# A change to a kernel

A Trainium2 kernel in raw Bass. Each change is traced through the code before it is run; then its result is given, and at the end why.

## The inputs

The reference program's inputs, by name, type and shape:

~~~text
x: float32 [8, 128, 512]
itok_B_0_23: int32 [8]
condB_coeffs: float32 [8]
L0_cond_W: float32 [512, 512]
L0_cond_b: float32 [512]
L0_cond_lora_As: float32 [32, 512, 16]
L0_cond_lora_Bs: float32 [32, 16, 512]
L0_attn_Wq: float32 [512, 4096]
L0_attn_Wk: float32 [512, 1024]
L0_attn_Wv: float32 [512, 1024]
L0_attn_Wo: float32 [4096, 512]
L0_attn_bo: float32 [512]
L0_ffn_gate_w: float32 [513, 3]
L0_ffn_gate_b: float32 [3]
L0_ffn_w1: float32 [3, 512, 512]
L0_ffn_b1: float32 [3, 512]
L0_ffn_w2: float32 [3, 512, 512]
L0_ffn_b2: float32 [3, 512]
~~~

## The kernel

This version passes the check below. Parts that the changes do not touch are left out, as marked.

~~~python
from contextlib import ExitStack
import concourse.bass as bass
from concourse import mybir
ALU = mybir.AluOpType
ACT = mybir.ActivationFunctionType
F32 = mybir.dt.float32
F32R = mybir.dt.float32r
I32 = mybir.dt.int32
AX_X = mybir.AxisListType.X
P = 128
B = 8
C = 512
KT = C // P
NG = 8
REP = 4
R = 16
LORA_SCALE = 2.0
NE = 3
VISION = int(P * 0.3)
ITEMS = NG * B
WA = C + 2 * P
HEADS = REP + 1
MASKED = -1e30
# ... lines 24 to 34 stand in the diff
    with eng.Fori(LOOP_FROM // UNROLL, LOOP_TO // UNROLL, 1) as i:
        for u in range(UNROLL):
            step(i * UNROLL + u, u)
    for n in range(LOOP_TO, STEPS):
        step(n, n % UNROLL)
def adaln_attention_moe(nc, x, itok, coeffs, W, bias, lora_As, lora_Bs, Wq, Wk, Wv, Wo, bo,
                        gate_w, gate_b, w1, b1, w2, b2,
                        c_cos, c_sin, c_mask, c_ident, c_lora, c_mean, c_first, out):
    with ExitStack() as ctx:
        place = [16512]
        def sb(name, cols, dt=F32, at=None):
            start = place[0] if at is None else at
            if at is None:
                place[0] += (cols * 4 + 31) // 32 * 32
            return nc.alloc_sbuf_tensor_at(name, [P, cols], dt, offset=start)
        acc = sb("acc", B * C)
        at_wa = place[0]
        wa_hi, wa_lo = sb("wa_hi", 8 * WA, F32R), sb("wa_lo", 8 * WA, F32R)
# ... lines 53 to 59 stand in the diff
        lora_pick = sb("lora_pick", B)
        mean_w = sb("mean_w", 2 * P)
        first_row = sb("first_row", P)
        gate_raw = sb("gate_raw", KT * 4)
        gate_hl = sb("gate_hl", KT * 8, F32R)
        gate_ratio, gate_bias = sb("gate_ratio", NE), sb("gate_bias", NE)
# ... lines 66 to 71 stand in the diff
        rot_c, rot_s = sb("rot_c", HEADS * P), sb("rot_s", HEADS * P)
        qk, qkT = sb("qk", HEADS * P), sb("qkT", HEADS * P)
        v_hi, v_lo = sb("v_hi", 4 * P, F32R), sb("v_lo", 4 * P, F32R)
        probs = sb("probs", C)
# ... lines 76 to 82 stand in the diff
        la_raw, la = sb("la_raw", B * KT * R), sb("la", B * KT * R)
        lb, bo_bc = sb("lb", C), sb("bo_bc", C)
        W_sb = sb("W_sb", KT * C, at=at_wa + 4 * 4 * WA)
# ... lines 86 to 92 stand in the diff
        def sb_late(name, cols, dt=F32):
# ... lines 94 to 113 stand in the diff
        s_wa_hi, s_wa_lo, s_wo_hi, s_wo_lo = sem("s_wa_hi"), sem("s_wa_lo"), sem("s_wo_hi"), sem("s_wo_lo")
        s_tr, s_tr_act, s_tr_dve = sem("s_tr"), sem("s_tr_act"), sem("s_tr_dve")
        s_u, s_uT, s_cond, s_hT, s_acc0 = sem("s_u"), sem("s_uT"), sem("s_cond"), sem("s_hT"), sem("s_acc0")
        s_prep0, s_gate = sem("s_prep0"), sem("s_gate")
# ... lines 118 to 124 stand in the diff
        s_x2, s_x4, s_lin, s_low, s_poly, s_abs = (sem("s_x2"), sem("s_x4"), sem("s_lin"), sem("s_low"),
                                                   sem("s_poly"), sem("s_abs"))
        s_h2T, s_h2_hi, s_h2_lo, s_logit = sem("s_h2T"), sem("s_h2_hi"), sem("s_h2_lo"), sem("s_logit")
        s_gmax, s_gexp, s_rank, s_pick, s_link = (sem("s_gmax"), sem("s_gexp"), sem("s_rank"),
                                                  sem("s_pick"), sem("s_link"))
        s_up, s_act, s_a_hi, s_a_lo, s_down, s_moe = (sem("s_up"), sem("s_act"), sem("s_a_hi"),
                                                      sem("s_a_lo"), sem("s_down"), sem("s_moe"))
        s_out = sem("s_out")
        s_link_pool = sem("s_link_pool")
        N_CONST = 13
        EXPERT0 = 4 * NG
        def load_a(eng, c, slot):
            reached(eng, s_wa_lo, c - 1)
            eng.sem_inc(s_issue, 1)
            to = raw_a[:, slot * WA:(slot + 1) * WA]
            if isinstance(c, int) and c >= EXPERT0:
                e, k = divmod(c - EXPERT0, KT)
                eng.dma_start(to[:, 0:C], w1[e, k * P:(k + 1) * P, :]).then_inc(s_raw_a[slot], 48)
                return
            rows, g = bass.ds((c & 3) * P, P), (c >> 2) & 7
            eng.dma_start(to[:, 0:C], Wq[rows, bass.ds(g * C, C)]).then_inc(s_raw_a[slot], 16)
            eng.dma_start(to[:, C:C + P], Wk[rows, bass.ds(g * P, P)]).then_inc(s_raw_a[slot], 16)
            eng.dma_start(to[:, C + P:WA], Wv[rows, bass.ds(g * P, P)]).then_inc(s_raw_a[slot], 16)
        def load_o(eng, c, slot):
            reached(eng, s_wo_lo, c - 1)
            eng.sem_inc(s_issue, 1)
            if isinstance(c, int) and c >= EXPERT0:
                e, k = divmod(c - EXPERT0, KT)
# ... lines 153 to 158 left out
        def split_a_hi(c, slot):
            n = a_cols(c)
            nc.scalar.wait_ge(s_raw_a[slot], 24 * (c - slot) + 48)
            nc.scalar.copy(wa_hi[:, bass.ds((c & 7) * WA, n)],
                           raw_a[:, slot * WA:slot * WA + n]).then_inc(s_wa_hi, 1)
        def split_o_hi(c, slot):
            nc.scalar.wait_ge(s_raw_o[slot], 8 * (c - slot) + 16)
            nc.scalar.copy(wo_hi[:, bass.ds((c & 7) * C, C)],
                           raw_o[:, slot * C:(slot + 1) * C]).then_inc(s_wo_hi, 1)
        def split_a_lo(c, slot):
            n = a_cols(c)
            nc.gpsimd.wait_ge(s_wa_hi, c + 1)
            at = bass.ds((c & 7) * WA, n)
            nc.gpsimd.tensor_tensor(wa_lo[:, at], raw_a[:, slot * WA:slot * WA + n],
                                    wa_hi[:, at].bitcast(F32), ALU.subtract).then_inc(s_wa_lo, 1)
        def split_o_lo(c, slot):
            nc.gpsimd.wait_ge(s_wo_hi, c + 1)
            at = bass.ds((c & 7) * C, C)
            nc.gpsimd.tensor_tensor(wo_lo[:, at], raw_o[:, slot * C:(slot + 1) * C],
                                    wo_hi[:, at].bitcast(F32), ALU.subtract).then_inc(s_wo_lo, 1)
        def chunk_a(n):
            return (n >> 1) + 4
        def chunk_o(n):
            return ((n - 3) >> 1) + 4
# ... lines 183 to 194 left out
        g_3 = lambda: vec(B * NE).rearrange("p (b e) -> p b e", e=NE)
# ... lines 196 to 200 left out
        g_ranks = vec(2 * B * NE)
        g_rank = g_ranks.rearrange("p (i b e) -> p i b e", i=2, e=NE)
        chosen_v = chosen[:].rearrange("p (b e) -> p b e", e=NE)
        def over_e(v):
            return v.unsqueeze(2).to_broadcast([P, B, NE])
        def over_b(v):
            return v.unsqueeze(1).to_broadcast([P, B, NE])
        block = ctx.enter_context(nc.Block())
        @block.sync
        def _(sp):
            half = B // 2 * C
            for i in range(2):
                sp.dma_start(acc[:, i * half:(i + 1) * half].rearrange("p (b c) -> p b c", c=C),
                             x[4 * i:4 * i + 4].rearrange("b t c -> t b c")).then_inc(s_x[i], 16)
            for r in range(B):
                slot = sp.value_load(itok.unsqueeze(0)[:, r:r + 1], min_val=0, max_val=lora_As.shape[0] - 1)
                sp.dma_start(la_raw[:, r * KT * R:(r + 1) * KT * R],
                             lora_As[bass.ds(slot, 1)].rearrange("a (p c) r -> p (a c r)", c=KT)).then_inc(s_lora, 16)
                sp.dma_start(lb[r * R:(r + 1) * R, :],
                             lora_Bs[bass.ds(slot, 1)].rearrange("a r o -> (a r) o")).then_inc(s_lora, 16)
            for c in range(4):
                load_a(sp, c, c % 2)
# ... lines 223 to 239 stand in the diff
        def _(act):
            act.dma_start(W_sb[:].rearrange("p (o i) -> p o i", o=KT),
                          W.rearrange("(o p) i -> p o i", p=P)).then_inc(s_W, 16)
            for to, src in (
                    (ident[:], c_ident), (coef[:], coeffs.partition_broadcast(P)),
                    (bias_rows[0:KT, :], bias.rearrange("(k p) -> k p", p=P)), (lora_pick[:], c_lora),
# ... lines 246 to 252 stand in the diff
                act.wait_ge(s_tr, j + 1)
                if j < 8:
                    act.copy(xT_v[:, :, j, :], bank(j).rearrange("p (k t) -> p k t", k=KT)).then_inc(s_tr_act, 1)
                else:
                    act.copy(WT[:, (j - 8) * C:(j - 7) * C], bank(j - 8)).then_inc(s_tr_act, 1)
            for c in range(4):
                split_a_hi(c, c % 2)
            for c in range(4):
                split_o_hi(c, c % 2)
            act.wait_ge(s_const, 16 * N_CONST)
            act.wait_ge(s_bias, 2)
            for j, (o, half) in enumerate(PIECES):
                act.wait_ge(s_cond, j + 1)
                act.activation(hT_v[:, 4 * half:4 * half + 4, o, :],
                               bank((2 + j) % 8).rearrange("p (b t) -> p b t", b=4),
                               ACT.Identity, bias=bias_col[:, o:o + 1]).then_inc(s_hT, 1)
            def stage_h(m, u):
                reached(act, s_qkv, m - 1)
                if isinstance(m, int) and m == 0:
# ... lines 272 to 274 left out
            def step(n, u):
                if live(n - 3):
                    act.wait_ge(s_PV, n - 2)
                    reached(act, s_Y, n - 3)
                    act.copy(oT_hi[:], bank(PV_BANK)).then_inc(s_oT_hi, 1)
                if live(n - 1):
                    act.wait_ge(s_T, n)
                    reached(act, s_S, n - 1)
                    act.copy(qkT[:, 0:C], bank(T_BANK))
# ... lines 284 to 291 stand in the diff
                    act.wait_ge(s_qkv, n + 1)
                    reached(act, s_PV, n - 3)
                    act.copy(v_hi[:, u * P:(u + 1) * P], bank(KV_BANK, P, 2 * P)).then_inc(s_v_hi, 1)
                if live(n - 2):
                    act.wait_ge(s_PT, n - 1)
                    reached(act, s_PV, n - 2)
# ... lines 298 to 326 stand in the diff
                func = (ACT.Tanh, ACT.Gelu, ACT.Silu)[e]
# ... lines 328 to 355 stand in the diff
            links = [0]
            def link(ins):
                links[0] += 1
# ... lines 359 to 368 stand in the diff
                    dve.tensor_copy(xT_v[:, :, j, :],
                                    bank(j).rearrange("p (k t) -> p k t", k=KT)).then_inc(s_tr_dve, 1)
                else:
                    dve.tensor_copy(WT[:, (j - 8) * C:(j - 7) * C], bank(j - 8)).then_inc(s_tr_dve, 1)
            dve.wait_ge(s_lora, 16 * 2 * B)
            dve.tensor_copy(la[:].rearrange("p (c b r) -> p c b r", c=KT, b=B), la_raw_v).then_inc(s_la, 1)
            for half in range(2):
                dve.wait_ge(s_u, half + 1)
                dve.tensor_tensor(u_T[:, half * C:(half + 1) * C].rearrange("p (b t) -> p b t", b=4),
                                  bank(half).rearrange("p (b t) -> p b t", b=4),
                                  lora_pick[:, 4 * half:4 * half + 4].unsqueeze(2).to_broadcast([P, 4, P]),
                                  ALU.mult).then_inc(s_uT, 1)
            dve.wait_ge(s_bias, 1)
            dve.tensor_copy(bias_col[:], bank(2, 0, KT + NE * KT)).then_inc(s_bias, 1)
# ... lines 383 to 385 left out
            link(dve.tensor_copy(gate_hl_v[:, :, 0, :], gate_v))
            dve.tensor_tensor(gate_hl_v[:, :, 1, :], gate_v, gate_hl_v[:, :, 0, :].bitcast(F32), ALU.subtract)
            def stage_h(m, u):
                dve.wait_ge(s_hs_hi, m + 1)
                dve.tensor_tensor(hs_lo[:, u % 2 * C:(u % 2 + 1) * C], hT[:, bass.ds((m & 7) * C, C)],
                                  hs_hi[:, u % 2 * C:(u % 2 + 1) * C].bitcast(F32), ALU.subtract).then_inc(s_hs_lo, 1)
            stage_h(0, 0)
            def step(n, u):
                if live(n - 4):
                    dve.wait_ge(s_Y, n - 3)
                    if isinstance(n, int) and n == 4:
                        dve.wait_ge(s_acc0, 1)
                    row = acc[:, bass.ds(((n - 4) & 7) * C, C)]
                    dve.tensor_tensor(row, bank(Y_BANK), row, ALU.add).then_inc(s_acc, 1)
                if live(n - 2):
                    q = u % 2
                    dve.wait_ge(s_exp, n - 1)
                    reached(dve, s_probs, n - 3)
                    dve.reciprocal(row_inv[:, q * REP:(q + 1) * REP], row_sum[:, q * REP:(q + 1) * REP]).then_inc(s_inv, 1)
                if live(n - 3):
                    dve.wait_ge(s_oT_hi, n - 2)
# ... lines 407 to 412 stand in the diff
                                      v_hi[:, u * P:(u + 1) * P].bitcast(F32), ALU.subtract).then_inc(s_v_lo, 1)
                    reached(dve, s_qk, n)
                    dve.tensor_tensor(rot_c[:], psum[:, 0:HEADS * P], cos_t[:], ALU.mult)
                    dve.tensor_tensor(rot_s[:].rearrange("p (m two) -> p m two", two=2), swap,
                                      sin_t[:].rearrange("p (m two) -> p m two", two=2), ALU.mult).then_inc(s_rot, 1)
                if live(n - 2):
                    dve.wait_ge(s_pT_hi, n - 1)
                    dve.tensor_tensor(pT_lo[:], bank(PT_BANK), pT_hi[:].bitcast(F32), ALU.subtract).then_inc(s_pT_lo, 1)
# ... lines 421 to 457 stand in the diff
                                  h2T_v[0][:, :, r, :].bitcast(F32), ALU.subtract).then_inc(s_h2_lo, 1)
# ... lines 459 to 466 stand in the diff
                logit = bank(PV_BANK, 0, 8 * B).rearrange("p (b s n) -> p b s n", b=B, s=2)
                link(dve.tensor_copy(g_log, logit[:, :, 0, 0:NE]))
                tt(g_log, logit[:, :, 1, 0:NE], g_log, ALU.add)
                link(dve.tensor_copy(g_stat, bank(Y_BANK, 0, 2 * B)))
                link(dve.tensor_scalar(g_vis, g_stat[:, B:2 * B], 1e-8, None, ALU.add))
                link(dve.reciprocal(g_vis, g_vis))
                tt(g_ratio, g_stat[:, 0:B], g_vis, ALU.mult)
                tt(g_t3, over_e(g_ratio), over_b(gate_ratio[:]), ALU.mult)
                tt(g_log, g_log, g_t3, ALU.add)
                tt(g_log, g_log, over_b(gate_bias[:]), ALU.add)
                link(dve.tensor_reduce(g_m, g_log, AX_X, ALU.max))
                dve.tensor_tensor(g_sub3, g_log, over_e(g_m), ALU.subtract).then_inc(s_gmax, 1)
                dve.wait_ge(s_gexp, 1)
                link(dve.tensor_reduce(g_den, g_exp3, AX_X, ALU.add))
                link(dve.reciprocal(g_den, g_den))
                tt(g_prob, g_exp3, over_e(g_den), ALU.mult)
                p0, p1, p2 = (g_prob[:, :, e] for e in range(NE))
# ... lines 484 to 486 left out
                link(dve.tensor_reduce(g_top, g_prob, AX_X, ALU.max))
# ... lines 488 to 491 left out
                for to, a in ((g_n01, g_a01), (g_n02, g_a02), (g_n12, g_a12)):
                    link(dve.tensor_scalar(to, a, -1.0, 1.0, ALU.mult, ALU.add))
                for e, (f0, f1, l0, l1) in enumerate(((g_a01, g_a02, g_n01, g_n02), (g_n01, g_a12, g_a01, g_n12),
                                                      (g_n02, g_n12, g_a02, g_a12))):
                    dve.tensor_tensor(g_rank[:, 0, :, e], f0, f1, ALU.mult)
                    link(dve.tensor_tensor(g_t3[:, :, e], l0, l1, ALU.mult))
                tt(g_t3, g_t3, g_rank[:, 0], ALU.add)
                dve.tensor_scalar(g_rank[:, 1], g_t3, -1.0, 1.0, ALU.mult, ALU.add).then_inc(s_rank, 1)
                tt(g_den, g_top, g_snd, ALU.add)
                link(dve.tensor_scalar(g_den, g_den, 1e-8, None, ALU.add))
                link(dve.reciprocal(g_den, g_den))
                tt(g_top, g_top, g_den, ALU.mult)
                tt(g_snd, g_snd, g_den, ALU.mult)
                dve.wait_ge(s_pick, 1)
                picked = bank(Y_BANK, 64, 64 + 2 * B * NE).rearrange("p (i b e) -> p i b e", i=2, e=NE)
                tt(g_t3, picked[:, 0], over_e(g_top), ALU.mult)
# ... lines 508 to 535 stand in the diff
                    add_bias(4 * i + t)
                    add_expert(4 * i + t)
                if i < 4:
                    for t in range(4):
                        expert_hi(4 * (i + 2) + t)
        @block.gpsimd
        def _(pool):
# ... lines 543 to 548 stand in the diff
            pool.wait_ge(s_tr, 8)
            acc_v = acc[:].rearrange("p (b c) -> p b c", b=B)
            pool.tensor_tensor(acc_v, acc_v, bo_bc[:].unsqueeze(1).to_broadcast([P, B, C]), ALU.add).then_inc(s_acc0, 1)
            for c in range(4):
                split_o_lo(c, c % 2)
            def step(n, u):
                if live(n - 2):
                    q = u % 2
                    pool.wait_ge(s_inv, n - 1)
# ... lines 558 to 564 stand in the diff
                if live(n):
# ... lines 566 to 600 stand in the diff
            def three(to, pairs, first=True, last=True):
                for i, (s_h, s_l, m_h, m_l) in enumerate(pairs):
                    pe.matmul(to, s_h, m_h, start=first and i == 0, stop=False)
                    pe.matmul(to, s_h, m_l, start=False, stop=False)
                    ins = pe.matmul(to, s_l, m_h, start=False, stop=last and i == len(pairs) - 1)
                return ins
            pe.wait_ge(s_const, 16 * N_CONST)
            for j in range(12):
# ... lines 609 to 614 left out
                for k in range(4):
                    src = x_v[:, j, k, :] if j < 8 else W_v[:, k, j - 8, :]
                    ins = pe.transpose(bank(j % 8, k * P, (k + 1) * P), src, ident[:])
                ins.then_inc(s_tr, 1)
# ... lines 619 to 622 left out
            for half in range(2):
                for k in range(KT):
                    ins = pe.matmul(bank(half), la[:, k * P:(k + 1) * P], xT[:, k * B * P + half * C:k * B * P + (half + 1) * C],
                                    start=(k == 0), stop=(k == KT - 1))
                ins.then_inc(s_u, 1)
            n_bias = KT + NE * KT
            pe.transpose(bank(2, 0, n_bias), bias_rows[0:n_bias, :], ident[0:n_bias, 0:n_bias]).then_inc(s_bias, 1)
            pe.wait_ge(s_bias, 2)
            for j, (o, half) in enumerate(PIECES):
                for k in range(KT):
                    pe.matmul(bank((2 + j) % 8), WT[:, k * C + o * P:k * C + (o + 1) * P],
                              xT[:, k * B * P + half * C:k * B * P + (half + 1) * C],
                              start=(k == 0), stop=False)
                pe.wait_ge(s_uT, 2 if j >= 6 else half + 1)
                pe.matmul(bank((2 + j) % 8), lb[:, o * P:(o + 1) * P], u_T[:, half * C:(half + 1) * C],
                          start=False, stop=True).then_inc(s_cond, 1)
            def transposes(m, u):
                pe.wait_ge(s_qk, m + 1)
                for r in range(HEADS):
                    to = bank(T_BANK, r * P, (r + 1) * P) if r < REP else bank(KV_BANK, KT_AT, KT_AT + P)
                    ins = pe.transpose(to, qk[:, r * P:(r + 1) * P], ident[:])
                ins.then_inc(s_T, 1)
            def project(n, u):
                pe.wait_ge(s_hs_lo, n + 1)
                pe.wait_ge(s_wa_lo, (n >> 3) * 4 + 4)
                q = u % 2 * C
                half = ((n >> 3) & 1) * (4 * WA)
                h = [(hs_hi[:, q + k * P:q + (k + 1) * P], hs_lo[:, q + k * P:q + (k + 1) * P]) for k in range(KT)]
                three(bank(Q_BANK), [(*h[k], wa_hi[:, bass.ds(half + k * WA, C)], wa_lo[:, bass.ds(half + k * WA, C)])
                                     for k in range(KT)])
                reached(pe, s_qkT, n)
                three(bank(KV_BANK, 0, 2 * P),
                      [(*h[k], wa_hi[:, bass.ds(half + k * WA + C, 2 * P)],
                        wa_lo[:, bass.ds(half + k * WA + C, 2 * P)]) for k in range(KT)]).then_inc(s_qkv, 1)
            def probs_transposes(m):
                pe.wait_ge(s_probs, m + 1)
                reached(pe, s_pT_lo, m)
                for r in range(REP):
                    ins = pe.transpose(bank(PT_BANK, r * P, (r + 1) * P), probs[:, r * P:(r + 1) * P], ident[:])
# ... lines 662 to 672 stand in the diff
                pe.wait_ge(s_wo_lo, (m >> 3) * 4 + 4)
                reached(pe, s_acc, m)
                half = ((m >> 3) & 1) * (4 * C)
                three(bank(Y_BANK), [(oT_hi[:, r * P:(r + 1) * P], oT_lo[:, r * P:(r + 1) * P],
                                      wo_hi[:, bass.ds(half + r * C, C)], wo_lo[:, bass.ds(half + r * C, C)])
                                     for r in range(REP)]).then_inc(s_Y, 1)
            def values(m, u):
                pe.wait_ge(s_pT_lo, m + 1)
                reached(pe, s_oT_lo, m)
                v = slice(u % 4 * P, (u % 4 + 1) * P)
                three(bank(PV_BANK), [(v_hi[:, v], v_lo[:, v], pT_hi[:], pT_lo[:])]).then_inc(s_PV, 1)
            def h2_transposes(r):
                h2 = h2_of(r)
                pe.wait_ge(s_poly, r + 1)
                reached(pe, s_h2_lo, r)
                for k in range(KT):
                    ins = pe.transpose(bank(H2_BANK, k * P, (k + 1) * P), h2[:, k * P:(k + 1) * P], ident[:])
                ins.then_inc(s_h2T, 1)
            def step(n, u):
# ... lines 692 to 696 left out
                    probs_transposes(n - 2)
                if live(n - 1):
                    scores(n - 1)
                if live(n - 3):
                    output(n - 3)
                if live(n - 2):
# ... lines 703 to 710 stand in the diff
                w = [(e % 2 * 4 + k) * WA + f * P for k in range(KT)]
                h = [k * B * P + half * C for k in range(KT)]
                three(bank(j % 2), [(wa_hi[:, w[k]:w[k] + P], wa_lo[:, w[k]:w[k] + P],
# ... lines 714 to 734 stand in the diff
                for k in range(KT):
                    at = slice(k * B * P + r * P, k * B * P + (r + 1) * P)
                    pe.matmul(to, h2T_hi[:, at], gate_hl[:, 8 * k:8 * k + 8], start=(k == 0), stop=False)
                    pe.matmul(to, h2T_lo[:, at], gate_hl[:, 8 * k:8 * k + 8], start=False, stop=(k == KT - 1))
# ... lines 739 to 751 stand in the diff
                        up(4 * (i + 2) + t)
_INS = ['x', 'itok_B_0_23', 'condB_coeffs', 'L0_cond_W', 'L0_cond_b', 'L0_cond_lora_As', 'L0_cond_lora_Bs',
        'L0_attn_Wq', 'L0_attn_Wk', 'L0_attn_Wv', 'L0_attn_Wo', 'L0_attn_bo', 'L0_ffn_gate_w', 'L0_ffn_gate_b',
        'L0_ffn_w1', 'L0_ffn_b1', 'L0_ffn_w2', 'L0_ffn_b2']
def constants():
# ... lines 757 to 759 left out
    scale = np.float32(P ** -0.5)
    cos = np.repeat(np.cos(angle), 2, axis=1)
    sin = np.stack([-np.sin(angle), np.sin(angle)], -1).reshape(P, P)
    heads = lambda t: np.concatenate([t * scale] * REP + [t], axis=1).astype(np.float32)
# ... lines 764 to 766 left out
    return {
        "c_cos": heads(cos), "c_sin": heads(sin),
        "c_mask": np.where(tok[None, :] > tok[:, None], MASKED, 0.0).astype(np.float32),
# ... lines 770 to 786 left out
~~~

## The check

Each version is built for the chip and then run in the instruction-level simulator with its race detector on. The run must end, and the outputs must be finite and agree with the reference within bounds. A version can fail by a data race, a semaphore race, a deadlock, NaN or inf, wrong values, a read of memory that it has not written, or a refusal by the build. The simulator fills memory that was never written with NaN and refuses most reads of bytes that still belong to an earlier tile.

## Change 1, to the kernel above

~~~diff
--- before.py
+++ after.py
@@ -24,11 +24,15 @@
 LOOP_FROM, LOOP_TO, UNROLL = 4, 56, 4
 STEPS = ITEMS + 4
 PREP_AT = ITEMS - 4
+UNITS = [(0, 0), (1, 0), (0, 1), (1, 1), (2, 0), (2, 1)]
 def live(m):
     return not isinstance(m, int) or 0 <= m < ITEMS
 def reached(eng, sem, value):
     if not isinstance(value, int) or value > 0:
         eng.wait_ge(sem, value)
+def tiles_in(n):
+    j = 2 * (n - ITEMS - 1) if isinstance(n, int) else -1
+    return (j, j + 1) if j >= 0 else ()
 def steps(eng, step):
     for n in range(LOOP_FROM):
         step(n, n % UNROLL)
@@ -53,7 +57,7 @@
         at_wo = place[0]
         wo_hi, wo_lo = sb("wo_hi", 8 * C, F32R), sb("wo_lo", 8 * C, F32R)
         raw_a, raw_o = sb("raw_a", 2 * WA), sb("raw_o", 2 * C)
-        ident, ident_r = sb("ident", P), sb("ident_r", P, F32R)
+        ident = sb("ident", P)
         coef = sb("coef", 8)
         bias_rows = sb("bias_rows", P)
         bias_col = sb("bias_col", KT + NE * KT)
@@ -66,6 +70,7 @@
         rs = sb("rs", B)
         router = sb("router", 560)
         chosen = sb("chosen", B * NE)
+        b2_bc, magnitude = sb("b2_bc", NE * C), sb("magnitude", C)
         at_hT = place[0]
         hT = sb("hT", B * C)
         hs_hi, hs_lo = sb("hs_hi", 2 * C, F32R), sb("hs_lo", 2 * C, F32R)
@@ -76,7 +81,7 @@
         pT_hi, pT_lo = sb("pT_hi", C, F32R), sb("pT_lo", C, F32R)
         oT_hi, oT_lo = sb("oT_hi", C, F32R), sb("oT_lo", C, F32R)
         cos_t, sin_t = sb("cos_t", HEADS * P), sb("sin_t", HEADS * P)
-        mask_raw, mask_r = sb("mask_raw", P), sb("mask_r", C, F32R)
+        mask = sb("mask", P)
         neg_max, row_sum, row_inv = sb("neg_max", 8), sb("row_sum", 8), sb("row_inv", 8)
         at_cond = place[0]
         xT, WT = sb("xT", KT * B * P), sb("WT", KT * C)
@@ -86,7 +91,8 @@
         u_T = sb("u_T", B * P, at=at_wo + 4 * 4 * C)
         h2T_hi = sb("h2T_hi", KT * B * P, F32R, at=at_cond)
         h2T_lo = sb("h2T_lo", KT * B * P, F32R, at=at_cond + 4 * KT * B * P)
-        x2, x4, low, low3, high, h2_even = (sb(f"poly{i}", C, at=at_hT + 4 * C * i) for i in range(6))
+        x2, x4, low, low3, high, h2_even = (sb(name, C, at=at_hT + 4 * C * i) for i, name in
+                                            enumerate(("x2", "x4", "low", "low3", "high", "h2_even")))
         h2_odd = sb("h2_odd", C, at=at_cond + 8 * KT * B * P)
         h2_of = lambda r: h2_odd if r % 2 else h2_even
         late = [at_hT + 4 * C * 6]
@@ -94,20 +100,19 @@
             late[0] += cols * 4
             assert late[0] <= at_cond
             return sb(name, cols, dt, at=late[0] - cols * 4)
-        a_hi, a_lo = sb_late("a_hi", 2 * KT * C, F32R), sb_late("a_lo", 2 * KT * C, F32R)
         a_f = sb_late("a_f", 2 * C)
-        b2_bc = sb_late("b2_bc", NE * C)
+        a_hl = [(sb_late(f"a_hi{i}", KT * C, F32R), sb_late(f"a_lo{i}", KT * C, F32R)) for i in range(2)]
         assert max(place[0], at_cond + 8 * KT * B * P + 4 * C) <= nc.sbuf_usable_end
         psum = ctx.enter_context(nc.psum_tensor("psum", [P, 8 * 512], F32))
         def bank(i, lo=0, hi=512):
             return psum[:, i * 512 + lo:i * 512 + hi]
         Q_BANK, KV_BANK, T_BANK, H2_BANK, S_BANK, PT_BANK, PV_BANK, Y_BANK = range(8)
+        DOWN_BANKS = (S_BANK, PT_BANK, T_BANK, H2_BANK)
         KT_AT = 2 * P
         def sem(name):
             return ctx.enter_context(nc.semaphore(name))
         s_x, s_W, s_const, s_lora, s_idx = ([sem("s_x0"), sem("s_x1")], sem("s_W"),
                                             sem("s_const"), sem("s_lora"), sem("s_idx"))
-        s_ident = sem("s_ident")
         s_issue, s_b2, s_bias, s_la = sem("s_issue"), sem("s_b2"), sem("s_bias"), sem("s_la")
         s_raw_a = [sem("s_raw_a0"), sem("s_raw_a1")]
         s_raw_o = [sem("s_raw_o0"), sem("s_raw_o1")]
@@ -118,7 +123,8 @@
         s_hs_hi, s_hs_lo, s_qkv, s_v_hi, s_v_lo = (sem("s_hs_hi"), sem("s_hs_lo"), sem("s_qkv"),
                                                    sem("s_v_hi"), sem("s_v_lo"))
         s_rot, s_qk, s_T, s_qkT, s_S = sem("s_rot"), sem("s_qk"), sem("s_T"), sem("s_qkT"), sem("s_S")
-        s_max, s_exp, s_inv, s_probs = sem("s_max"), sem("s_exp"), sem("s_inv"), sem("s_probs")
+        s_masked, s_max, s_exp, s_inv, s_probs = (sem("s_masked"), sem("s_max"), sem("s_exp"),
+                                                   sem("s_inv"), sem("s_probs"))
         s_PT, s_pT_hi, s_pT_lo = sem("s_PT"), sem("s_pT_hi"), sem("s_pT_lo")
         s_PV, s_oT_hi, s_oT_lo = sem("s_PV"), sem("s_oT_hi"), sem("s_oT_lo")
         s_Y, s_acc = sem("s_Y"), sem("s_acc")
@@ -223,17 +229,18 @@
             for c in range(4):
                 load_o(sp, c, c % 2)
             def step(n, u):
-                if u % 2 == 0 and (not isinstance(n, int) or n < 68):
+                if isinstance(n, int) and n >= ITEMS:
+                    load_a(sp, EXPERT0 + 4 + n - ITEMS, n % 2)
+                elif u % 2 == 0:
                     load_a(sp, chunk_a(n), u // 2)
                 if u % 2 == 1 and (not isinstance(n, int) or n >= 3):
                     load_o(sp, chunk_o(n), 1 - u // 2)
             steps(sp, step)
-            for load, c in ((load_o, 37), (load_o, 38), (load_a, 38), (load_a, 39), (load_o, 39), (load_a, 40),
-                            (load_o, 40), (load_a, 41), (load_a, 42), (load_a, 43), (load_o, 41), (load_o, 42),
-                            (load_o, 43)):
+            for load, c in ((load_o, 37), (load_a, 40), (load_a, 41), (load_o, 38), (load_o, 39), (load_o, 40),
+                            (load_o, 41), (load_a, 42), (load_a, 43), (load_o, 42), (load_o, 43)):
                 load(sp, c, c % 2)
             for r in range(B):
-                sp.wait_ge(s_moe, 2 * B + r + 1)
+                sp.wait_ge(s_moe, 16 + r + 1)
                 sp.dma_start(out[r], acc[:, r * C:(r + 1) * C]).then_inc(s_out, 16)
             sp.wait_ge(s_out, 16 * B)
         @block.scalar
@@ -246,7 +253,7 @@
                     (bias_rows[KT:KT + NE * KT, :], b1.rearrange("e (k p) -> (e k) p", p=P)),
                     (mean_w[:], c_mean), (first_row[:], c_first),
                     (gate_ratio[:], gate_w[C].partition_broadcast(P)), (gate_bias[:], gate_b.partition_broadcast(P)),
-                    (cos_t[:], c_cos), (sin_t[:], c_sin), (mask_raw[:], c_mask),
+                    (cos_t[:], c_cos), (sin_t[:], c_sin), (mask[:], c_mask),
                     (bo_bc[:], bo.partition_broadcast(P))):
                 act.dma_start(to, src).then_inc(s_const, 16)
             for j in range(0, 12, 2):
@@ -284,8 +291,12 @@
                     act.copy(qkT[:, C:], bank(KV_BANK, KT_AT, KT_AT + P)).then_inc(s_qkT, 1)
                 if live(n + 1):
                     stage_h(n + 1, u + 1)
-                if u % 2 == 0 and (not isinstance(n, int) or n < 64):
+                if isinstance(n, int) and n >= ITEMS:
+                    split_a_hi(EXPERT0 + 4 + n - ITEMS, n % 2)
+                elif u % 2 == 0:
                     split_a_hi(chunk_a(n), u // 2)
+                if isinstance(n, int) and n == STEPS - 1:
+                    act.wait_ge(s_Y, ITEMS)
                 if u % 2 == 1 and (not isinstance(n, int) or n >= 3):
                     split_o_hi(chunk_o(n), 1 - u // 2)
                 if live(n):
@@ -298,29 +309,37 @@
                     act.copy(pT_hi[:], bank(PT_BANK)).then_inc(s_pT_hi, 1)
                 if live(n - 1):
                     act.wait_ge(s_max, n)
-                    reached(act, s_PT, n - 1)
                     q = (u + 1) % 2
                     for r in range(REP):
                         col = q * REP + r
-                        ins = act.activation(probs[:, r * P:(r + 1) * P], bank(S_BANK, r * P, (r + 1) * P), ACT.Exp,
+                        ins = act.activation(probs[:, r * P:(r + 1) * P], probs[:, r * P:(r + 1) * P], ACT.Exp,
                                              bias=neg_max[:, col:col + 1], accum_out=row_sum[:, col:col + 1])
                     ins.then_inc(s_exp, 1)
+                for j in tiles_in(n - 1):
+                    expert(j)
                 if isinstance(n, int) and PREP_AT < n:
                     h2T_evacuate(n - PREP_AT - 1)
                 if isinstance(n, int) and PREP_AT <= n:
-                    squares(n - PREP_AT)
-            def squares(r):
+                    terms(n - PREP_AT)
+            def terms(r):
+                row = acc[:, r * C:(r + 1) * C]
+                def linear(to, i):
+                    return act.activation(to[:], row, ACT.Identity, scale=coef[:, i + 1:i + 2], bias=coef[:, i:i + 1])
                 act.wait_ge(s_acc, ITEMS - B + r + 1)
                 reached(act, s_poly, r)
-                reached(act, s_low, r)
-                act.activation(x2[:], acc[:, r * C:(r + 1) * C], ACT.Square).then_inc(s_x2, 1)
+                act.wait_ge(s_hs_lo, PREP_AT + 2)
+                act.activation(x2[:], row, ACT.Square).then_inc(s_x2, 1)
+                linear(low, 0)
+                linear(low3, 2).then_inc(s_lin, 1)
                 act.wait_ge(s_x2, r + 1)
-                act.activation(x4[:], x2[:], ACT.Square).then_inc(s_x4, 1)
+                act.activation(x4[:], x2[:], ACT.Square)
+                linear(high, 4).then_inc(s_x4, 1)
             def h2T_evacuate(r):
                 act.wait_ge(s_h2T, r + 1)
                 act.copy(h2T_v[0][:, :, r, :], bank(H2_BANK).rearrange("p (k t) -> p k t", k=KT)).then_inc(s_h2_hi, 1)
+                act.activation(magnitude[:], h2_of(r)[:], ACT.Abs, accum_out=rs[:, r:r + 1]).then_inc(s_abs, 1)
             def expert(j):
-                e, f = j // 8, j % 4
+                e, f = UNITS[j // 4][0], j % 4
                 act.wait_ge(s_up, j + 1)
                 reached(act, s_a_hi, j - 1)
                 reached(act, s_a_lo, j - 1)
@@ -328,28 +347,23 @@
                 act.activation(a_f[:, j % 2 * C:(j % 2 + 1) * C], bank(j % 2), func,
                                bias=bias_col[:, KT + e * KT + f:KT + e * KT + f + 1]).then_inc(s_act, 1)
             steps(act, step)
-            expert(0)
-            expert(1)
+            expert(4)
+            expert(5)
+            split_o_hi(EXPERT0 + 5, 1)
+            expert(6)
             h2T_evacuate(7)
-            act.wait_ge(s_Y, ITEMS)
-            for c in range(EXPERT0 + 4, EXPERT0 + 8):
-                split_a_hi(c, c % 2)
-            expert(2)
-            expert(3)
-            for c in range(EXPERT0 + 4, EXPERT0 + 8):
-                if c >= chunk_o(STEPS + 1):
-                    split_o_hi(c, c % 2)
+            expert(7)
+            split_o_hi(EXPERT0 + 6, 0)
+            split_o_hi(EXPERT0 + 7, 1)
             act.wait_ge(s_gmax, 1)
             act.activation(g_exp, g_sub, ACT.Exp).then_inc(s_gexp, 1)
-            for j in range(4, 8):
-                expert(j)
             for j in range(8, 24):
-                if 8 <= j < 12:
-                    act.wait_ge(s_up, 8)
-                    split_a_hi(EXPERT0 + j, j % 2)
                 if 12 <= j < 16:
-                    act.wait_ge(s_down, 8)
-                    split_o_hi(EXPERT0 + j - 4, j % 2)
+                    act.wait_ge(s_up, 12)
+                    split_a_hi(EXPERT0 + j - 4, j % 2)
+                if 16 <= j < 20:
+                    act.wait_ge(s_down, 12)
+                    split_o_hi(EXPERT0 + j - 8, j % 2)
                 expert(j)
         @block.vector
         def _(dve):
@@ -359,10 +373,6 @@
                 ins.then_inc(s_link, 1)
                 dve.wait_ge(s_link, links[0])
             dve.memset(gate_raw[:], 0.0).then_inc(s_prep0, 1)
-            dve.wait_ge(s_const, 16 * N_CONST)
-            dve.tensor_copy(ident_r[:], ident[:])
-            dve.tensor_copy(mask_r[:].rearrange("p (r s) -> p r s", r=REP),
-                            mask_raw[:].unsqueeze(1).to_broadcast([P, REP, P])).then_inc(s_ident, 1)
             for j in range(1, 12, 2):
                 dve.wait_ge(s_tr, j + 1)
                 if j < 8:
@@ -407,6 +417,8 @@
                     dve.tensor_tensor(oT_lo[:], bank(PV_BANK), oT_hi[:].bitcast(F32), ALU.subtract).then_inc(s_oT_lo, 1)
                 if live(n + 1):
                     stage_h(n + 1, u + 1)
+                if isinstance(n, int) and PREP_AT < n:
+                    polynomial(n - PREP_AT - 1)
                 if live(n):
                     dve.wait_ge(s_v_hi, n + 1)
                     dve.tensor_tensor(v_lo[:, u * P:(u + 1) * P], bank(KV_BANK, P, 2 * P),
@@ -421,37 +433,30 @@
                 if live(n - 1):
                     q = (u + 1) % 2
                     dve.wait_ge(s_S, n)
+                    reached(dve, s_PT, n - 1)
+                    scores = probs[:].rearrange("p (r s) -> p r s", r=REP)
+                    dve.tensor_tensor(scores, bank(S_BANK).rearrange("p (r s) -> p r s", r=REP),
+                                      mask[:].unsqueeze(1).to_broadcast([P, REP, P]), ALU.add).then_inc(s_masked, 1)
+                    dve.wait_ge(s_masked, n)
                     reached(dve, s_exp, n - 2)
-                    dve.tensor_reduce(neg_max[:, q * REP:(q + 1) * REP],
-                                      bank(S_BANK).rearrange("p (r s) -> p r s", r=REP), AX_X, ALU.max,
+                    dve.tensor_reduce(neg_max[:, q * REP:(q + 1) * REP], scores, AX_X, ALU.max,
                                       negate=True).then_inc(s_max, 1)
+                for j in tiles_in(n - 1):
+                    expert_hi(j)
                 if isinstance(n, int) and PREP_AT < n:
                     h2T_evacuate(n - PREP_AT - 1)
-                if isinstance(n, int) and PREP_AT <= n:
-                    polynomial(n - PREP_AT)
             def polynomial(r):
-                row = acc[:, r * C:(r + 1) * C]
-                def linear(to, i):
-                    return dve.tensor_scalar(to[:], row, coef[:, i + 1:i + 2], coef[:, i:i + 1], ALU.mult, ALU.add)
+                h2 = h2_of(r)
                 dve.wait_ge(s_acc, ITEMS - B + r + 1)
-                h2 = h2_of(r)
-                reached(dve, s_abs, r)
                 reached(dve, s_h2T, r - 1)
-                dve.wait_ge(s_hs_lo, PREP_AT + 2)
-                linear(low, 0)
-                linear(low3, 2).then_inc(s_lin, 1)
-                linear(high, 4)
-                linear(h2, 6)
+                reached(dve, s_abs, r - 1)
+                link(dve.tensor_scalar(h2[:], acc[:, r * C:(r + 1) * C], coef[:, 7:8], coef[:, 6:7], ALU.mult, ALU.add))
                 dve.wait_ge(s_x4, r + 1)
-                link(dve.engine_nop())
                 link(dve.tensor_tensor(h2[:], h2[:], x2[:], ALU.mult))
                 link(dve.tensor_tensor(h2[:], h2[:], high[:], ALU.add))
                 link(dve.tensor_tensor(h2[:], h2[:], x4[:], ALU.mult))
                 dve.wait_ge(s_low, r + 1)
                 dve.tensor_tensor(h2[:], h2[:], low[:], ALU.add).then_inc(s_poly, 1)
-                dve.wait_ge(s_poly, r + 1)
-                dve.tensor_reduce(rs[:, r:r + 1], h2[:], AX_X, ALU.add,
-                                  apply_absolute_value=True).then_inc(s_abs, 1)
             def h2T_evacuate(r):
                 dve.wait_ge(s_h2_hi, r + 1)
                 dve.tensor_tensor(h2T_v[1][:, :, r, :], bank(H2_BANK).rearrange("p (k t) -> p k t", k=KT),
@@ -459,8 +464,7 @@
             def expert_hi(j):
                 dve.wait_ge(s_act, j + 1)
                 reached(dve, s_down, 4 * (j // 4 - 1))
-                at = (j // 4 % 2 * KT + j % 4) * C
-                dve.tensor_copy(a_hi[:, at:at + C], a_f[:, j % 2 * C:(j % 2 + 1) * C]).then_inc(s_a_hi, 1)
+                dve.tensor_copy(a_hl[j // 4 % 2][0][:, j % 4 * C:(j % 4 + 1) * C], a_f[:, j % 2 * C:(j % 2 + 1) * C]).then_inc(s_a_hi, 1)
             def route():
                 tt = lambda to, a, b_, op: link(dve.tensor_tensor(to, a, b_, op))
                 dve.wait_ge(s_logit, 1)
@@ -508,28 +512,27 @@
                 tt(g_u3, picked[:, 1], over_e(g_snd), ALU.mult)
                 tt(chosen_v, g_t3, g_u3, ALU.add)
             def add_bias(j):
-                e, r = j // 8, j % 8
+                e, r = UNITS[j // 4][0], 4 * UNITS[j // 4][1] + j % 4
                 row = acc[:, r * C:(r + 1) * C]
                 link(dve.scalar_tensor_tensor(out=row, in0=b2_bc[:, e * C:(e + 1) * C],
                                               scalar=chosen[:, r * NE + e:r * NE + e + 1], in1=row,
                                               op0=ALU.mult, op1=ALU.add))
             def add_expert(j):
-                e, r = j // 8, j % 8
+                e, r = UNITS[j // 4][0], 4 * UNITS[j // 4][1] + j % 4
                 row = acc[:, r * C:(r + 1) * C]
                 dve.wait_ge(s_down, j + 1)
-                dve.scalar_tensor_tensor(out=row, in0=bank(S_BANK + j % 2),
+                dve.scalar_tensor_tensor(out=row, in0=bank(DOWN_BANKS[j % 4]),
                                          scalar=chosen[:, r * NE + e:r * NE + e + 1], in1=row,
                                          op0=ALU.mult, op1=ALU.add).then_inc(s_moe, 1)
                 dve.wait_ge(s_moe, j + 1)
             steps(dve, step)
-            expert_hi(0)
+            polynomial(7)
+            expert_hi(4)
+            expert_hi(5)
+            expert_hi(6)
             h2T_evacuate(7)
-            expert_hi(1)
-            expert_hi(2)
-            expert_hi(3)
+            expert_hi(7)
             route()
-            for j in range(4, 8):
-                expert_hi(j)
             dve.wait_ge(s_b2, 16)
             for i in range(6):
                 for t in range(4):
@@ -543,6 +546,7 @@
             pool.wait_ge(s_prep0, 1)
             pool.dma_start(gate_raw[:].rearrange("p (k n) -> p k n", k=KT)[:, :, 0:NE],
                            gate_w[0:C].rearrange("(k p) n -> p k n", p=P)).then_inc(s_gate, 16)
+            pool.dma_start(b2_bc[:], b2.rearrange("e c -> (e c)").partition_broadcast(P)).then_inc(s_b2, 16)
             for c in range(4):
                 split_a_lo(c, c % 2)
             pool.wait_ge(s_const, 16 * N_CONST)
@@ -558,7 +562,9 @@
                     v = probs[:].rearrange("p (r s) -> p r s", r=REP)
                     pool.tensor_tensor(v, v, row_inv[:, q * REP:(q + 1) * REP].unsqueeze(2).to_broadcast([P, REP, P]),
                                        ALU.mult).then_inc(s_probs, 1)
-                if u % 2 == 0 and (not isinstance(n, int) or n < 64):
+                if isinstance(n, int) and n >= ITEMS:
+                    split_a_lo(EXPERT0 + 4 + n - ITEMS, n % 2)
+                elif u % 2 == 0:
                     split_a_lo(chunk_a(n), u // 2)
                 if u % 2 == 1 and (not isinstance(n, int) or n >= 3):
                     split_o_lo(chunk_o(n), 1 - u // 2)
@@ -566,35 +572,33 @@
                     pool.wait_ge(s_rot, n + 1)
                     reached(pool, s_T, n)
                     pool.tensor_tensor(qk[:], rot_c[:], rot_s[:], ALU.add).then_inc(s_qk, 1)
+                for j in tiles_in(n - 1):
+                    expert_lo(j)
                 if isinstance(n, int) and PREP_AT <= n:
                     r = n - PREP_AT
                     pool.wait_ge(s_lin, r + 1)
-                    pool.wait_ge(s_x4, r + 1)
                     pool.tensor_tensor(low3[:], low3[:], x2[:], ALU.mult).then_inc(s_link_pool, 1)
                     pool.wait_ge(s_link_pool, r + 1)
                     pool.tensor_tensor(low[:], low[:], low3[:], ALU.add).then_inc(s_low, 1)
             def expert_lo(j):
                 pool.wait_ge(s_a_hi, j + 1)
-                at = (j // 4 % 2 * KT + j % 4) * C
-                pool.tensor_tensor(a_lo[:, at:at + C], a_f[:, j % 2 * C:(j % 2 + 1) * C],
-                                   a_hi[:, at:at + C].bitcast(F32), ALU.subtract).then_inc(s_a_lo, 1)
+                a_hi, a_lo = a_hl[j // 4 % 2]
+                at = slice(j % 4 * C, (j % 4 + 1) * C)
+                pool.tensor_tensor(a_lo[:, at], a_f[:, j % 2 * C:(j % 2 + 1) * C],
+                                   a_hi[:, at].bitcast(F32), ALU.subtract).then_inc(s_a_lo, 1)
             steps(pool, step)
-            pool.wait_ge(s_Y, ITEMS)
-            pool.dma_start(b2_bc[:], b2.rearrange("e c -> (e c)").partition_broadcast(P)).then_inc(s_b2, 16)
-            expert_lo(0)
-            expert_lo(1)
-            for c in range(EXPERT0 + 4, EXPERT0 + 8):
-                split_a_lo(c, c % 2)
-            expert_lo(2)
-            expert_lo(3)
-            for c in range(EXPERT0 + 4, EXPERT0 + 8):
-                if c >= chunk_o(STEPS + 1):
-                    split_o_lo(c, c % 2)
-            for j in range(4, 24):
-                if 8 <= j < 12:
-                    split_a_lo(EXPERT0 + j, j % 2)
+            expert_lo(4)
+            expert_lo(5)
+            split_o_lo(EXPERT0 + 5, 1)
+            expert_lo(6)
+            expert_lo(7)
+            split_o_lo(EXPERT0 + 6, 0)
+            split_o_lo(EXPERT0 + 7, 1)
+            for j in range(8, 24):
                 if 12 <= j < 16:
-                    split_o_lo(EXPERT0 + j - 4, j % 2)
+                    split_a_lo(EXPERT0 + j - 4, j % 2)
+                if 16 <= j < 20:
+                    split_o_lo(EXPERT0 + j - 8, j % 2)
                 expert_lo(j)
         @block.tensor
         def _(pe):
@@ -662,11 +666,10 @@
                 ins.then_inc(s_PT, 1)
             def scores(m):
                 pe.wait_ge(s_qkT, m + 1)
-                reached(pe, s_exp, m)
-                pe.matmul(bank(S_BANK), ident_r[:], mask_r[:], start=True, stop=False, skip_group_check=True)
+                reached(pe, s_masked, m)
                 for r in range(REP):
                     ins = pe.matmul(bank(S_BANK, r * P, (r + 1) * P), qkT[:, r * P:(r + 1) * P],
-                                    qkT[:, C:C + P], start=False, stop=(r == REP - 1), skip_group_check=True)
+                                    qkT[:, C:C + P], start=True, stop=True)
                 ins.then_inc(s_S, 1)
             def output(m):
                 pe.wait_ge(s_oT_lo, m + 1)
@@ -703,8 +706,10 @@
                     values(n - 2, u + 2)
                 if isinstance(n, int) and PREP_AT < n < PREP_AT + 7:
                     h2_transposes(n - PREP_AT - 1)
+                for j in tiles_in(n):
+                    up(j)
             def up(j):
-                e, half, f = j // 8, j // 4 % 2, j % 4
+                (e, half), f = UNITS[j // 4], j % 4
                 pe.wait_ge(s_h2_lo, 4 * half + 4)
                 pe.wait_ge(s_wa_lo, EXPERT0 + 4 * e + 4)
                 reached(pe, s_act, j - 1)
@@ -714,21 +719,21 @@
                                      h2T_hi[:, h[k]:h[k] + C], h2T_lo[:, h[k]:h[k] + C])
                                     for k in range(KT)]).then_inc(s_up, 1)
             def down(j):
-                e, i, t = j // 8, j // 4, j % 4
+                i, t = j // 4, j % 4
+                e = UNITS[i][0]
                 pe.wait_ge(s_a_lo, 4 * i + 4)
                 pe.wait_ge(s_wo_lo, EXPERT0 + 4 * e + 4)
-                reached(pe, s_moe, j - 1)
-                a = [(i % 2 * KT + f) * C + t * P for f in range(KT)]
+                reached(pe, s_moe, j - 3)
+                a_hi, a_lo = a_hl[i % 2]
+                a = [f * C + t * P for f in range(KT)]
                 w = [(e % 2 * 4 + f) * C for f in range(KT)]
-                three(bank(S_BANK + j % 2), [(a_hi[:, a[f]:a[f] + P], a_lo[:, a[f]:a[f] + P],
+                three(bank(DOWN_BANKS[j % 4]), [(a_hi[:, a[f]:a[f] + P], a_lo[:, a[f]:a[f] + P],
                                               wo_hi[:, w[f]:w[f] + C], wo_lo[:, w[f]:w[f] + C])
                                              for f in range(KT)]).then_inc(s_down, 1)
-            pe.wait_ge(s_ident, 1)
             steps(pe, step)
-            for f in range(4):
-                up(f)
-                if f < 2:
-                    h2_transposes(6 + f)
+            up(6)
+            h2_transposes(7)
+            up(7)
             pe.wait_ge(s_h2_lo, B)
             for r in range(B):
                 to = bank(PV_BANK, 8 * r, 8 * r + 8)
@@ -739,13 +744,12 @@
             pe.wait_ge(s_abs, B)
             pe.matmul(bank(Y_BANK, 0, B), mean_w[:, 0:P], rs[:], start=True, stop=True)
             pe.matmul(bank(Y_BANK, B, 2 * B), mean_w[:, P:2 * P], rs[:], start=True, stop=True).then_inc(s_logit, 1)
-            for j in range(4, 7):
-                up(j)
+            down(0)
+            down(1)
             pe.wait_ge(s_rank, 1)
             pe.matmul(bank(Y_BANK, 64, 64 + 2 * B * NE), first_row[:], g_ranks, start=True, stop=True).then_inc(s_pick, 1)
-            up(7)
             for i in range(6):
-                for t in range(4):
+                for t in range(2 if i == 0 else 0, 4):
                     down(4 * i + t)
                 if i < 4:
                     for t in range(4):
~~~

### Trace

1. The hunks in order.
 - Helpers: `UNITS`, and `tiles_in(n)`, which gives tiles (0,1), (2,3), (4,5) at n = 65, 66, 67.
 - SBUF: `ident_r`, `mask_raw`, `mask_r` go. `mask`, `b2_bc`, `magnitude` join the main allocation. `a_hl` replaces `a_hi`/`a_lo`.
 - PSUM: `DOWN_BANKS` = banks 4, 5, 2, 3 replaces two banks.
 - Semaphores: `s_ident` goes, `s_masked` comes.
 - sync: chunks 36 to 39 load at n = 64 to 67, and the tail list is reordered.
 - scalar: splits of 36 to 39 in the steps; `Exp` in place on `probs`; `terms` replaces `squares`; `Abs` with `accum_out` into `rs`; experts 0 to 3 in the steps.
 - vector: mask add, `polynomial` one step later, `expert_hi` in the steps.
 - gpsimd: early `b2` DMA, splits and `expert_lo` in the steps.
 - tensor: `scores` without the mask matmul, `up` in the steps, new tail, new `down` banks.

2. Space, in bytes from 16512.
 - `acc` 16384, `wa` 49152, `wo` 32768, `raw` 10240: 108544.
 - `ident` through `gate_bias`: 2944, giving 111488.
 - `rs`, `router`, `chosen`: 2368, giving 113856. `b2_bc` and `magnitude`: 8192, so `at_hT` is at 122048 relative.
 - `hT` 16384, `hs` 8192, the rotary and `qk` tensors 10240, `v` 4096, `probs` 2048, `pT` and `oT` 8192, `cos`/`sin` 5120, `mask` 512, small ones 96: 176928. So `at_cond` = 193440.
 - `xT` to `bo_bc` end at 226208. The other term is 193440 + 32768 + 2048 = 228256.
 - The Trainium skill's SBUF page puts the active size at 224 KiB = 229376, leaving 1120 bytes. The exact `sbuf_usable_end` is not printed, but nothing shown puts it below this sum.
 - Late area: 12288 + 4096 + 32768 = 49152, below 54880, so its assertion holds.

3. New scores path. Is `probs` overwritten while still in use? Vector waits `s_S >= n` and `s_PT >= n-1` before the add. The second means that the transposes of item n-2 have read `probs`. At n = 5, `s_PT >= 4` covers items 0 to 3. The sum is waited on through `s_masked >= n` before the reduce, and scalar's `Exp` waits `s_max >= n`. Bank 4 is rewritten only after `reached(pe, s_masked, m)`. The four matmuls each start and finish a group on disjoint columns, so a cleared written-bit costs no partial sum. The add has one PSUM input and one SBUF input, which is legal on vector. This closes.

4. Splits in the last steps. Chunk 36 goes to `wa_hi` block 4, holding group 7's weights, read by `project(56..63)`. Scalar has passed `act.wait_ge(s_qkv, n + 1)` with 64 at n = 63, before n = 64. Chunk 39 reaches block 7 at n = 67 behind the same wait. Raw slot 0 for chunk 36 needs 24*36+48 = 912 = 19*48, which matches. `split_o_hi(36)` at n = 67 overwrites `wo_hi` block 4, and `act.wait_ge(s_Y, ITEMS)` stands before it. `output(63)` is issued at n = 66 on tensor, so this wait can be met.

5. Polynomial. `terms(0)` at n = 60 waits `s_hs_lo >= 62`, freeing `hT` rows 0 to 5. `terms(r)` waits `s_poly >= r`, coming from vector's `polynomial(r-1)` at n = 60+r, placed before vector's mask work; scalar meets its own `s_max` wait first, but vector's `polynomial(r-1)` needs only `s_x4`/`s_low` of the previous step. No cycle. Pool's `s_lin` follows the writes of `x2` and `low` on scalar, a strict-FIFO queue, and scalar itself waits `s_x2` only after `s_lin`. `low` is rewritten only after `s_poly`, which is behind vector's `s_low` wait. These close.

6. Up tiles in the steps. `up(0)` and `up(1)` at n = 65 write banks 0 and 1. The last readers of these are the rotation (behind `s_qk`), `v_lo` and the `qkT` copy; tensor waited `s_qkT >= 64` at n = 64, and `values(63)` at n = 65 waits `s_pT_lo >= 64`, later on vector than `v_lo`. Weights: `s_wa_lo >= 36` for tiles 0 to 3, `>= 40` for tile 4 at n = 67; chunk 39 is split by scalar before `expert(2)` in that step. `a_f` lies on `hT` rows 6 and 7, last read for item 63 at n = 62. `a_hl[0]` lies on `hs` and then the rotary and `qk` tensors, dead by n = 66. These close.

7. Which `h2_transposes(r)` are issued? In the steps the condition is `PREP_AT < n < PREP_AT + 7`, that is 60 < n < 67, with argument n - 61:
 - n = 61 gives r = 0; n = 64 gives r = 3; n = 66 gives r = 5; n = 67 fails the test.
 So r = 0 to 5 in the steps. The removed tail had `if f < 2: h2_transposes(6 + f)`, giving 6 and 7. The new tail is `up(6)`, `h2_transposes(7)`, `up(7)`. Is r = 6 issued anywhere else? `s_h2T` is incremented only by `h2_transposes`, and the unchanged omitted lines before `probs_transposes(n - 2)` cannot hold it: the old version would then have issued nine against eight evacuations, with a repeated row. The call for r = 6 is gone.

8. Consequence, by counts. After the steps `s_h2T` = 6.
 - Scalar at n = 67 runs `h2T_evacuate(6)`: `act.wait_ge(s_h2T, r + 1)` wants 7.
 - Vector at n = 67 runs `h2T_evacuate(6)`: `dve.wait_ge(s_h2_hi, r + 1)` wants 7, which only scalar gives.
 - Tensor's only remaining `h2_transposes` is r = 7: it has `reached(pe, s_h2_lo, r)`, which wants 7, and only vector's evacuation 6 gives that. The increment that would lift `s_h2T` to 7 stands behind this wait.
 Tensor waits for vector, vector for scalar, scalar for tensor. No other engine increments any of the three.

9. Where does tensor stop exactly? `up(4)` and `up(5)` at n = 67 wait `s_act >= 3` and `>= 4`, from `expert(2)` and `expert(3)`, which scalar runs before its blocked evacuation. `up(6)` in the tail wants `s_act >= 5`, from `expert(4)`, which scalar issues only after its steps, behind the blocked `h2T_evacuate(6)`. So tensor already stops in `up(6)`; were it to pass, `h2_transposes(7)` would stop it. Correction to step 8: the first tensor wait in the cycle is `reached(pe, s_act, j - 1)` with j = 6. The cycle stands either way.

10. Remaining places. The early `b2` DMA writes its own buffer, and `dve.wait_ge(s_b2, 16)` precedes its read. `down(j)` reuses a bank after `s_moe >= j-3`, which matches four banks. The router and down tail lie behind the stopped engines.

11. Forecast. The missing `h2_transposes(6)` stops tensor, vector and scalar on every schedule. No earlier unordered access was found; the narrow SBUF margin is the only smaller doubt. The run should end in a deadlock.

Verdict before the run: it deadlocks (chance of passing: 3 in 100).

### Result

The version deadlocked.

~~~text
DeadlockException: Deadlock detected!
simulate(): machine quiescent with 45 timeline(s) still parked — deadlock:
  core 0 I-1136: parked on SemWait { wait: SyncWait { sync_type: semaphore, id: 157, ant_name: Some("s_h2T"), wait_mode: sem_ge_imm, wait_value: Some(7), wait_reg: None }, receive_overhead_ns: 8 }
  core 0 I-1841: parked on SemWait { wait: SyncWait { sync_type: semaphore, id: 158, ant_name: Some("s_h2_hi"), wait_mode: sem_ge_imm, wait_value: Some(7), wait_reg: None }, receive_overhead_ns: 7 }
  core 0 I-2371: parked on SemWait { wait: SyncWait { sync_type: semaphore, id: 153, ant_name: Some("s_lin"), wait_mode: sem_ge_imm, wait_value: Some(8), wait_reg: None }, receive_overhead_ns: 35 }
[cut]
~~~

## Trying a fix

Steps 7 and 8 found it: the parked waits for `s_h2T` 7 and `s_h2_hi` 7 are the two evacuations of r = 6. `s_lin` 8 is pool behind `terms(7)`; the message is cut there. A repair must issue `h2_transposes(6)` before `up(6)`; the step loop suits.

~~~diff
--- before.py
+++ after.py
@@ -705,5 +705,5 @@
                 if live(n - 2):
                     values(n - 2, u + 2)
-                if isinstance(n, int) and PREP_AT < n < PREP_AT + 7:
+                if isinstance(n, int) and PREP_AT < n < PREP_AT + 8:
                     h2_transposes(n - PREP_AT - 1)
                 for j in tiles_in(n):
~~~

At n = 67 tensor now issues row 6, beside both evacuations of it. Its `s_poly` 7 comes from `polynomial(6)` early in vector's step, its `s_h2_lo` 6 from step 66, so no cycle forms; the tail still issues row 7, and the count ends at 8. The risk is the tail, which has never run to its end: reordered loads, four `down` banks, reused `a_hl` memory. Recounting its waits found no cycle or unordered access. Chance of passing: 88 in 100.

The patched version passed the check.

The run confirms that row 6 was what the steps and the tail lacked: the check passes to its end, though the patched version was not run on a chip. The patch cures the fault and gives up no part of the change. At n = 67, `up(4)` and `up(5)` now stand behind row 6's wait for `s_poly`. A call just before `up(6)` in the tail is another place by the code.

## Why change 1 failed

The deciding rule comes from the code: a wait needs an increment that can still be reached. Before the change, the tail's `h2_transposes(6 + f)` supplied the rows that the guarded step loop leaves out. A chip would hang too (not run); the Trainium skill's page "Debugging Trainium Hangs" names unsatisfiable semaphore waits as a cause.

The trace in hindsight. The forecast was right. Step 7 decided it by evaluating the guard through n = 67 and comparing it with the changed tail; step 9 moved tensor's stop to `up(6)`. Step 5 is false in "needs only `s_x4`/`s_low` of the previous step": `polynomial` also waits on `s_acc`, on `s_h2T` through `reached(dve, s_h2T, r - 1)` and on `s_abs`. For row 6 the `s_h2T` wait is 5, which the six issued transposes meet, so vector gets past it. Step 7 inferred the content of left-out lines from the old count of calls; the pass of the patched version, with one call added, agrees with that count. Step 2 left `sbuf_usable_end` open, and the simulated run shows that the build accepted the space.

To carry over. When a change moves or drops iterations of a call in a guarded loop or its tail, list the indices issued by both and match them against every index the consumers wait for.
